# A change to a kernel

A Trainium2 kernel in raw Bass. Each change is traced through the code before it is run; then its result is given, and at the end why.

## The inputs

From the reference program:

~~~python
kernel_name = 'mk_adj_preln_d1_adj_r2_8ef8c2'
_drawn_inputs = setup_inputs
def setup_inputs(seed: int=0):
    np.random.seed(seed)
    _w = jnp.asarray
    def _rec_inputs():
        import jax
        import jax.numpy as jnp
        _gk = jax.random.key(seed)
        x = 7.22e-05 + 1 * jax.random.normal(jax.random.fold_in(_gk, 1), (32, 256, 128), jnp.float32)
        _a = jax.random.bernoulli(jax.random.fold_in(_gk, 2), 0.0078125, (32, 256, 256))
        _af = _a.astype(jnp.float32)
        adj = _af
        _nm = jnp.ones((32, 256), dtype=bool)
        nodemask = jnp.where(_nm, 1.0, 0.0).astype(jnp.float32)
        return (x, adj, nodemask)
    x, adj, nodemask = _rec_inputs()
    def _L0_gnn_setup():
        import jax, jax.numpy as jnp
        import numpy as np
        B, N, D, C, L = (64, 256, 128, 128, 5)
        EDGE_P = 0.02
        def _gru_cell(m, h, w_ih, w_hh, b_ih, b_hh):
            gi = m @ w_ih.T + b_ih
            gh = h @ w_hh.T + b_hh
            i_r, i_z, i_n = jnp.split(gi, 3, axis=-1)
            h_r, h_z, h_n = jnp.split(gh, 3, axis=-1)
            r = jax.nn.sigmoid(i_r + h_r)
            z = jax.nn.sigmoid(i_z + h_z)
            n = jnp.tanh(i_n + r * h_n)
            return (1.0 - z) * n + z * h
        key = jax.random.key(seed)
        ks = jax.random.split(key, 8)
        x = jax.random.normal(ks[0], (B, N, D), dtype=jnp.float32)
        adj = (jax.random.uniform(ks[1], (B, N, N)) < EDGE_P).astype(jnp.float32)
        mask = jnp.ones((B, N), dtype=jnp.float32)
        s = 1.0 / np.sqrt(C).astype(np.float32)
        weight = jax.random.uniform(ks[2], (L, C, C), minval=-s, maxval=s, dtype=jnp.float32)
        w_ih = jax.random.uniform(ks[3], (3 * C, C), minval=-s, maxval=s, dtype=jnp.float32)
        w_hh = jax.random.uniform(ks[4], (3 * C, C), minval=-s, maxval=s, dtype=jnp.float32)
        b_ih = jax.random.uniform(ks[5], (3 * C,), minval=-s, maxval=s, dtype=jnp.float32)
        b_hh = jax.random.uniform(ks[6], (3 * C,), minval=-s, maxval=s, dtype=jnp.float32)
        return dict(x=x, adj=adj, mask=mask, weight=weight, w_ih=w_ih, w_hh=w_hh, b_ih=b_ih, b_hh=b_hh)
    _L0_gnn_all = _L0_gnn_setup()
    _L0_gnn_in = {k: v for k, v in _L0_gnn_all.items() if k in ('weight', 'w_ih', 'w_hh', 'b_ih', 'b_hh')}
    del _L0_gnn_all
    return {'x': x, 'adj': adj, 'nodemask': nodemask, 'L0_gnn_weight': _L0_gnn_in['weight'], 'L0_gnn_w_ih': _L0_gnn_in['w_ih'], 'L0_gnn_w_hh': _L0_gnn_in['w_hh'], 'L0_gnn_b_ih': _L0_gnn_in['b_ih'], 'L0_gnn_b_hh': _L0_gnn_in['b_hh']}
def setup_inputs(seed=0):
    import zlib
    import numpy as np
    out = dict(_drawn_inputs(seed))
    spreads = {}
    factors = {}
    for name, (base, spread) in spreads.items():
        noise = np.random.default_rng([zlib.crc32(name.encode()), seed]).standard_normal(out[name].shape)
        drawn = base * np.exp(spread * noise) if base else spread * noise
        out[name] = jnp.asarray(drawn.astype(out[name].dtype))
    for name, factor in factors.items():
        out[name] = (out[name] * factor).astype(out[name].dtype)
    return out
~~~

## The kernel

This version passes the check below. Lines that stand in the diff are not repeated here, as marked.

~~~python
from contextlib import ExitStack
import concourse.bass as bass
from concourse import mybir
FP32 = mybir.dt.float32
FP16 = mybir.dt.float16
I32 = mybir.dt.int32
ALU = mybir.AluOpType
ACT = mybir.ActivationFunctionType
AX = mybir.AxisListType
B, N, D, L = 32, 256, 128, 5
G3 = 3 * D
PAIRS = B // 2
COLS = 2 * N
LOG_PAIRS = PAIRS.bit_length() - 1
CH = COLS // 128
STEPS = L * PAIRS
GP = 4
LOG_GP = GP.bit_length() - 1
GSTEPS = L * GP
GLAST = GSTEPS - GP
PREP = 4
STRETCHES = [(False, -PREP, 0)]
# ... lines 23 to 28 stand in the diff
S_AGG = S_H * S_A
S_V = 2.0 ** 14
def gnn_program(nc, x, adj, nodemask, weight, w_ih, w_hh, b_ih, b_hh, out):
    x_v = x.rearrange("(t b) (k q) d -> t q (b k) d", b=2, q=128)
    adj_v = adj.rearrange("(t b) (k q) j -> t q (b k) j", b=2, q=128)
    out_v = out.rearrange("(t b) (k q) d -> t q (b k) d", b=2, q=128)
    mask_v = nodemask.rearrange("b (k q) -> (b k) q", q=128)
    ctx = ExitStack()
    with ctx:
        def sb(name, shape, dt):
            return ctx.enter_context(nc.sbuf_tensor(name, shape, dt))
        def pb(name, shape, dt=FP32):
            return ctx.enter_context(nc.psum_tensor(name, shape, dt))
        def sem(name):
            return ctx.enter_context(nc.semaphore(name))
        xs = sb("xs", [128, PAIRS, CH, D], FP32)
        h = sb("h", [128, PAIRS, COLS], FP32)
        hT = sb("hT", [128, PAIRS, 2, COLS], FP16)
        hN = sb("hN", [128, PAIRS, 2, CH, D], FP16)
        A = sb("A", [128, PAIRS, CH, N], FP16)
        VT = sb("VT", [128, L, 2, G3], FP16)
        WT = sb("WT", [128, 2, G3], FP16)
        ident = sb("ident", [128, 128], FP32)
        ones_row = sb("ones_row", [1, 128], FP32)
        minus_half = sb("minus_half", [128, CH], FP32)
        rows = sb("rows", [70, 128], FP32)
        mask_t = sb("mask_t", [128, 2 * B], FP32)
        bias = sb("bias", [128, 6], FP32)
        bias_r = sb("bias_r", [128, 1], FP32)
        bias_z = sb("bias_z", [128, 1], FP32)
        bias_hn = sb("bias_hn", [128, 1], FP32)
        w_max = sb("w_max", [128, 3], FP32)
        warm = sb("warm", [1, 1], FP32)
        top = sb("top", [1, 8], FP32)
        scales = sb("scales", [128, 3], FP32)
        adj_in = [sb(f"adj_in{i}", [128, CH, N], FP32) for i in range(2)]
        stats = [sb(f"stats{i}", [128, CH, 6], FP32) for i in range(2)]
        moments = [sb(f"moments{i}", [128, CH, 2], FP32) for i in range(2)]
        var_s = [sb(f"var_s{i}", [128, CH], FP32) for i in range(2)]
        minus_mean = [sb(f"minus_mean{i}", [128, CH], FP32) for i in range(2)]
        rstd = [sb(f"rstd{i}", [128, CH], FP32) for i in range(2)]
        shift = [sb(f"shift{i}", [128, CH], FP32) for i in range(2)]
        h0 = [sb(f"h0{i}", [128, CH, D], FP32) for i in range(2)]
        agg = [sb(f"agg{i}", [128, 2, COLS], FP16) for i in range(2)]
        ru = [sb(f"ru{i}", [128, COLS], FP32) for i in range(2)]
        z = [sb(f"z{i}", [128, COLS], FP32) for i in range(2)]
        n = [sb(f"n{i}", [128, COLS], FP32) for i in range(2)]
        zh = [sb(f"zh{i}", [128, COLS], FP32) for i in range(2)]
        raw = h[:, GP:PAIRS, :].rearrange("p a c -> p (a c)")
        w_raw = raw[:, 0:L * D].rearrange("p (l e) -> p l e", l=L)
        ih_raw = raw[:, 640:1024].rearrange("p (g e) -> p g e", g=3)
        hh_raw = raw[:, 1024:1408].rearrange("p (g e) -> p g e", g=3)
        ihT = raw[:, 1408:1792]
        wlT = raw[:, 1792:2432].rearrange("p (l d) -> p l d", l=L)
        y = [adj_in[1][:, 2 * i:2 * i + 2, :].rearrange("p a c -> p (a c)") for i in range(2)]
        p_r = pb("p_r", [128, COLS])
        p_z = pb("p_z", [128, COLS])
        p_in = pb("p_in", [128, COLS])
        p_hn = pb("p_hn", [128, COLS])
# ... lines 88 to 93 stand in the diff
        s_adj_in = sem("adj_in_sem")
        s_out = [sem(f"out_sent{i}") for i in range(2)]
        s_pool_own = sem("pool_own")
        s_ident = sem("ident_ready")
        s_ones = sem("ones_ready")
        s_dve_own = sem("dve_own")
        s_pe_setup = sem("pe_setup")
        s_setup_used = sem("setup_used")
        s_whi = sem("weights_hi")
        s_weights = sem("weights_ready")
        s_scales = sem("scales_ready")
        s_bias = sem("bias_ready")
        s_stats_own = sem("stats_own")
        s_moments = sem("moments_ready")
        s_var = sem("var_ready")
        s_rstd = sem("rstd_ready")
        s_shift = sem("shift_ready")
        s_x0 = sem("h0_ready")
        s_h0hi = sem("h0_hi_ready")
        s_h0lo = sem("h0_lo_ready")
        s_ht0 = sem("hT0_ready")
        s_h0 = sem("h0_in_h")
        s_a = sem("a_ready")
        s_agg = sem("agg_done")
        s_agghi = sem("agg_hi_ready")
        s_agglo = sem("agg_lo_ready")
        s_pr = sem("p_r_done")
        s_pz = sem("p_z_done")
        s_pin = sem("p_in_done")
        s_r = sem("r_ready")
        s_z = sem("z_ready")
        s_t = sem("t_ready")
        s_u = sem("u_ready")
        s_n = sem("n_ready")
        s_v = sem("v_own")
        s_zh = sem("zh_ready")
        s_hnew = sem("h_new_ready")
        s_hi = sem("hi_ready")
        s_lo = sem("lo_ready")
        s_hn = [sem(f"hN_ready{i}") for i in range(2)]
        s_ty = sem("ty_done")
# ... lines 135 to 140 stand in the diff
            if isinstance(count, int) and count <= 0:
                return
            eng.wait_ge(s, count)
        def group(k):
            return k // GSTEPS
        def slot(s, k):
            return (s & (GP - 1)) + GP * group(k)
        def half(s):
            return s >> 1
# ... lines 150 to 156 stand in the diff
            return s - GLAST * (group(k) + 1)
        def first(k):
            return real(k) and k % GSTEPS < GP
        def prepared(s, k, stage):
            if -PREP + stage <= k < GP - PREP + stage:
                return s + PREP - stage, (k + PREP - stage) % 2
            start = GSTEPS * group(k) + GP
            if k >= 0 and start <= k < STEPS - GSTEPS and k % GP == stage:
                return ((s - start) >> LOG_GP) + GP * (group(k) + 1), 0
            return None
        def before(q):
            return q - 1 if isinstance(q, int) and q < GP else q
        def run(eng, step):
            for loop, a, b in STRETCHES:
                if loop:
                    with eng.Fori(a // GP, b // GP) as i:
                        for k in range(GP):
                            step(i * GP + k, a + k)
                else:
                    for s in range(a, b):
                        step(s, s)
        @block.sync
        def _(sp):
            def pair_of(q):
                return nc.s_assert_within(q, 0, PAIRS - 1, skip_runtime_bounds_check_because="the loops end there")
            def slot_of(s, k):
                if isinstance(s, int):
                    return slot(s, k)
                return pair_of(s - (s >> LOG_GP) * GP + GP * group(k))
            def to_nodes(pair):
                return sp.dma_start_transpose(hN[:, pair, :, :, :].rearrange("p t c d -> p (t c) d"),
                                              hT[:, pair, :, :].rearrange("p t c -> p (t c)"))
            def to_features(pair):
                return sp.dma_start_transpose(hT[:, pair, :, :].rearrange("p t (c q) -> p (t c) q", c=CH),
                                              hN[:, pair, :, :, :].rearrange("p t c d -> p (t c d)"))
            def load_adj(q, w):
                wait(sp, s_adj_in, 16 * q)
                wait(sp, s_a, before(q))
                sp.dma_start(adj_in[w][:, :, :], adj_v[pair_of(q)]).then_inc(s_adj_in, 16)
            def load_x(q):
                wait(sp, s_x_in[1], 16 * (q - 2))
                sp.dma_start(xs[:, pair_of(q), :, :], x_v[pair_of(q)]).then_inc(s_x_in[1], 16)
            def first_parts(s, k):
                if p := prepared(s, k, 2):
                    q, _ = p
                    wait(sp, s_h0lo, q + 1)
                    wait(sp, s_ht0, 16 * q)
                    to_features(pair_of(q)).then_inc(s_ht0, 16)
            def step(s, k):
                if k >= 0 and (p := prepared(s, k, 0)):
                    load_adj(*p)
                    if GP <= k < STEPS - GSTEPS - GP:
                        load_x(p[0] + 1)
                first_parts(s, k)
                if split(k - 1):
                    o, w = s - 1, (k - 1) % 2
                    wait(sp, s_lo, o + 1)
                    wait(sp, s_hn[w], 16 * half(o))
                    to_nodes(slot_of(o, k - 1)).then_inc(s_hn[w], 16)
                if -PREP + 1 < k < 0 and (p := prepared(s, k, 0)):
# ... lines 217 to 228 stand in the diff
            load_adj(0, 0)
            sp.wait_ge(s_x_in[1], 16)
            sp.dma_start(xs[:, 2:GP, :, :].rearrange("q t c d -> q (t c) d"),
                         x_v[2:GP].rearrange("t q c d -> q (t c) d")).then_inc(s_x_in[1], 16)
            load_adj(1, 1)
            run(sp, step)
            for w in range(2):
                sp.wait_ge(s_out[w], 16 * (PAIRS // 2))
        @block.tensor
        def _(pe):
            def setup(k):
                if k == -PREP:
                    pe.wait_ge(s_ident, 1)
                    pe.wait_ge(s_w_in[0], 16)
                    for g in range(3):
                        t = nc.tensor.transpose(p_r[:, g * D:(g + 1) * D], ih_raw[:, g, :], ident[:, :])
                    t.then_inc(s_pe_setup, 1)
                    pe.wait_ge(s_w_in[2], 16)
                    for l in range(L):
                        bank = p_z if l < 4 else p_in
                        c = (l % 4) * D
                        t = nc.tensor.transpose(bank[:, c:c + D], w_raw[:, l, :], ident[:, :])
                    t.then_inc(s_pe_setup, 1)
                    pe.wait_ge(s_w_in[1], 16)
                    for g in range(3):
                        nc.tensor.transpose(p_hn[:, g * D:(g + 1) * D], hh_raw[:, g, :], ident[:, :])
                if k == -PREP + 1:
                    pe.wait_ge(s_dve_own, OWN_MAX)
                    for i in range(3):
# ... lines 258 to 265 stand in the diff
                    nc.tensor.matmul(p_s[:, 384:387], ones_row[0:1, :], top[0:1, 0:3], start=True, stop=True
                                     ).then_inc(s_pe_setup, 1)
                if k == -PREP + 2:
                    pe.wait_ge(s_small_in, 48)
# ... lines 270 to 280 stand in the diff
                    return
                a, w = s + 1, (k + 1) % 2
                pair = slot(a, k + 1)
                if first(k + 1):
                    wait(pe, s_h0lo, pair + 1)
                    wait(pe, s_a, pair + 1)
                    if k + 1 == 1:
                        pe.wait_ge(s_weights, 1)
                else:
                    wait(pe, s_hn[w], 16 * (half(a - GP) + 1))
                wait(pe, s_agglo, a - 1)
                for b in range(2):
                    for m in range(4):
                        hf, part = m // 2, m % 2
                        t = nc.tensor.matmul(p_agg[w][:, b * N:(b + 1) * N], hN[:, pair, part, 2 * b + hf, :],
                                             A[:, pair, 2 * b + hf, :], start=(m == 0), stop=(m == 3))
                t.then_inc(s_agg, 1)
# ... lines 298 to 312 stand in the diff
                    hi, lo = hT[:, pair, 0, :], hT[:, pair, 1, :]
                    ahi, alo = agg[k % 2][:, 0, :], agg[k % 2][:, 1, :]
                    def products(bank, gate, table, data, start, stop):
                        c = gate * D
                        nc.tensor.matmul(bank[:, :], table[:, 0, c:c + D], data[0], start=start, stop=False)
                        nc.tensor.matmul(bank[:, :], table[:, 0, c:c + D], data[1], start=False, stop=False)
                        return nc.tensor.matmul(bank[:, :], table[:, 1, c:c + D], data[0], start=False, stop=stop)
                    V = VT[:, layer, :, :]
                    if k == 0:
                        pe.wait_ge(s_weights, 1)
                    if k == GP:
                        pe.wait_ge(s_weights, L)
                    if first(k):
                        wait(pe, s_ht0, 16 * (pair + 1))
                    wait(pe, s_t, s)
                    products(p_hn, 2, WT, (hi, lo), True, True)
                    wait(pe, s_r, s)
                    products(p_r, 0, WT, (hi, lo), True, False)
                    wait(pe, s_agglo, s + 1)
                    products(p_r, 0, V, (ahi, alo), False, True).then_inc(s_pr, 1)
                    aggregate(s, k)
                    wait(pe, s_z, s)
                    products(p_z, 1, WT, (hi, lo), True, False)
                    products(p_z, 1, V, (ahi, alo), False, True).then_inc(s_pz, 1)
                    setup(k)
                    if k == 0:
                        pe.wait_ge(s_weights, 2)
                    wait(pe, s_u, s)
                    products(p_in, 2, V, (ahi, alo), True, True).then_inc(s_pin, 1)
# ... lines 342 to 347 stand in the diff
                    act.dma_start(hh_raw, w_hh.rearrange("(g f) e -> f g e", g=3)).then_inc(s_w_in[1], 16)
                    act.wait_ge(s_ones, 1)
                    nc.scalar.activation(warm[:, :], ones_row[0:1, 0:1], ACT.Sigmoid)
# ... lines 351 to 372 stand in the diff
                    if part == 0:
                        wait(act, s_shift, q + 1)
                        wait(act, s_h0lo, before(q))
                    for c in range(2 * part, 2 * part + 2):
                        t = nc.scalar.activation(h0[w][:, c, :], xs[:, q, c, :], ACT.Relu,
                                                 bias=shift[w][:, c:c + 1], scale=rstd[w][:, c:c + 1])
                    if part == 1:
                        t.then_inc(s_x0, 1)
            def step(s, k):
                if k < 0:
                    setup(k)
                if real(k - 1):
                    o = s - 1
                    wait(act, s_u, o + 1)
                    nc.scalar.activation(n[(k - 1) % 2][:, :], ru[(k - 1) % 2][:, :], ACT.Tanh,
                                         bias=bias[:, 2:3], scale=scales[:, 2:3]).then_inc(s_n, 1)
                if p := prepared(s, k, 2):
                    q, w = p
                    wait(act, s_x0, q + 1)
# ... lines 392 to 397 stand in the diff
                    nc.scalar.activation(ru[k % 2][:, :], p_r[:, :], ACT.Sigmoid, bias=bias_r[:, :],
                                         scale=scales[:, 2:3]).then_inc(s_r, 1)
                if real(k + 1):
                    a, w = s + 1, (k + 1) % 2
                    wait(act, s_agg, a + 1)
# ... lines 403 to 411 stand in the diff
                    wait(act, s_hnew, o + 1)
                    nc.scalar.activation(hT[:, pair, 0, :], h[:, pair, :], ACT.Copy).then_inc(s_hi, 1)
                if real(k):
                    wait(act, s_pz, s + 1)
                    wait(act, s_hnew, s - 1)
                    nc.scalar.activation(z[k % 2][:, :], p_z[:, :], ACT.Sigmoid, bias=bias_z[:, :],
                                         scale=scales[:, 2:3]).then_inc(s_z, 1)
                if k >= 0:
# ... lines 420 to 425 stand in the diff
            own = [0]
            def chained(ins):
                own[0] += 1
                ins.then_inc(s_dve_own, 1)
                dve.wait_ge(s_dve_own, own[0])
            def setup(k):
                if k == -PREP:
                    dve.wait_ge(s_w_in[0], 16)
                    nc.vector.tensor_reduce(w_max[:, 0:1], ih_raw, AX.XY, ALU.max, apply_absolute_value=True)
                    dve.wait_ge(s_w_in[2], 16)
                    nc.vector.tensor_reduce(w_max[:, 1:2], w_raw, AX.XY, ALU.max, apply_absolute_value=True)
                    dve.wait_ge(s_w_in[1], 16)
                    chained(nc.vector.tensor_reduce(w_max[:, 2:3], hh_raw, AX.XY, ALU.max, apply_absolute_value=True))
                    assert own[0] == OWN_MAX
                if k == -PREP + 1:
                    dve.wait_ge(s_pe_setup, 3)
                    chained(nc.vector.tensor_reduce(top[:, 4:7], p_s[0:1, 0:384].rearrange("p (i c) -> p i c", i=3),
                                                    AX.X, ALU.max))
                    chained(nc.vector.tensor_scalar(top[:, 4:5], top[:, 4:5], float(D), top[:, 5:6],
                                                    ALU.mult, ALU.mult))
                    chained(nc.vector.tensor_tensor(top[:, 3:4], top[:, 4:5], top[:, 6:7], ALU.max))
                    chained(nc.vector.tensor_scalar(top[:, 3:4].bitcast(I32), top[:, 3:4].bitcast(I32), 0x7F800000,
                                                    None, ALU.bitwise_and))
                    chained(nc.vector.tensor_scalar(top[:, 3:4], top[:, 3:4], 2.0 ** -60, 2.0 ** 100,
                                                    ALU.max, ALU.min))
                    chained(nc.vector.reciprocal(top[:, 7:8], top[:, 3:4]))
                    nc.vector.tensor_scalar(top[:, 2:3], top[:, 3:4], 1.0 / (S_V * S_AGG), None, ALU.mult)
                    nc.vector.tensor_scalar(top[:, 1:2], top[:, 7:8], S_V * S_AGG / S_H, None, ALU.mult)
                    chained(nc.vector.tensor_scalar(top[:, 0:1], top[:, 7:8], S_V, None, ALU.mult))
# ... lines 455 to 463 stand in the diff
                    nc.vector.tensor_tensor(bias_z[:, :], bias[:, 1:2], bias[:, 4:5], ALU.add)
                    nc.vector.tensor_scalar(bias_hn[:, :], bias[:, 5:6], scales[:, 0:1], S_AGG, ALU.mult, ALU.mult
                                            ).then_inc(s_bias, 1)
# ... lines 467 to 473 stand in the diff
                    o, w = s - 3, (k - 3) % 2
                    e = end_count(o, k - 3)
                    wait(dve, s_hn[w], 16 * (half(o) + 1))
                    wait(dve, s_out[w], 16 * half(e))
# ... lines 478 to 498 stand in the diff
                    for c in range(CH):
                        t = nc.vector.bn_aggr(moments[w][:, c, :], stats[w][:, c, :])
                    t.then_inc(s_moments, 1)
                    wait(dve, s_moments, q + 1)
                    wait(dve, s_shift, before(q))
                    nc.vector.tensor_scalar(var_s[w][:, :], moments[w][:, :, 1], EPS, 1.0 / S_H ** 2,
                                            ALU.add, ALU.mult)
                    nc.vector.tensor_scalar(minus_mean[w][:, :], moments[w][:, :, 0], -1.0, None, ALU.mult
                                            ).then_inc(s_var, 1)
            def adjacency_tile(s, k):
                if p := prepared(s, k, 1 if k < GP else 2):
                    q, w = p
                    wait(dve, s_adj_in, 16 * (q + 1))
                    nc.vector.tensor_scalar(A[:, q, :, :], adj_in[w][:, :, :], 0.0, S_A,
                                            ALU.not_equal, ALU.mult).then_inc(s_a, 1)
            def step(s, k):
                if real(k - 1):
                    o, w = s - 1, (k - 1) % 2
# ... lines 517 to 528 stand in the diff
                        dve.wait_ge(s_x_in[0], 16)
                    else:
                        wait(dve, s_x_in[1], 16 * min(q, 2) if k <= 0 else 16 * (q - 1))
                    for c in range(CH):
# ... lines 533 to 538 stand in the diff
                    setup(k)
                result_parts(s, k)
                if real(k - 1):
                    o, w = s - 1, (k - 1) % 2
                    wait(dve, s_n, o + 1)
                    nc.vector.scalar_tensor_tensor(n[w][:, :], z[w][:, :], 1.0, n[w][:, :],
                                                   ALU.subtract, ALU.mult).then_inc(s_v, 1)
                if k >= 0:
                    moments_of(s, k)
                masked(s, k)
                if k <= 0:
                    setup(k)
# ... lines 551 to 557 stand in the diff
                    wait(dve, s_v, o + 1)
# ... lines 559 to 564 stand in the diff
                                                   ALU.add, ALU.mult).then_inc(s_t, 1)
                if real(k + 1):
                    a, w = s + 1, (k + 1) % 2
                    wait(dve, s_agghi, a + 1)
                    nc.vector.tensor_tensor(agg[w][:, 1, :], p_agg[w][:, :], agg[w][:, 0, :], ALU.subtract
                                            ).then_inc(s_agglo, 1)
                if k >= 0:
                    adjacency_tile(s, k)
                if p := prepared(s, k, 3):
                    q, _ = p
                    wait(dve, s_ht0, 16 * (q + 1))
                    nc.vector.tensor_tensor(h[:, q, :], hT[:, q, 0, :], hT[:, q, 1, :], ALU.add).then_inc(s_h0, 1)
            nc.vector.memset(ones_row[:, :], 1.0).then_inc(s_ones, 1)
            run(dve, step)
        @block.gpsimd
        def _(pool):
            nc.gpsimd.memset(minus_half[:, :], -0.5)
            nc.gpsimd.memset(ident[:, :], 0.0).then_inc(s_pool_own, 1)
            pool.wait_ge(s_pool_own, 1)
            nc.gpsimd.affine_select(out=ident[:, :], in_=ident[:, :], compare_op=ALU.not_equal, fill=1.0, base=0,
                                    pattern=[[-1, 128]], channel_multiplier=1).then_inc(s_ident, 1)
            def step(s, k):
                if p := prepared(s, k, 2):
                    q, w = p
                    wait(pool, s_h0hi, q + 1)
                    nc.gpsimd.tensor_tensor(hN[:, q, 1, :, :], h0[w][:, :, :], hN[:, q, 0, :, :], ALU.subtract
                                            ).then_inc(s_h0lo, 1)
                if p := prepared(s, k, 0):
                    q, w = p
                    wait(pool, s_var, q + 1)
                    wait(pool, s_x0, before(q))
                    nc.gpsimd.tensor_tensor(rstd[w][:, :], var_s[w][:, :], minus_half[:, :], ALU.pow
                                            ).then_inc(s_rstd, 1)
# ... lines 598 to 604 stand in the diff
                                            ALU.add).then_inc(s_y, 1)
                if split(k - 1):
                    o = s - 1
                    pair = slot(o, k - 1)
                    wait(pool, s_hi, o + 1)
                    nc.gpsimd.tensor_tensor(hT[:, pair, 1, :], h[:, pair, :], hT[:, pair, 0, :], ALU.subtract
                                            ).then_inc(s_lo, 1)
                if real(k):
                    if first(k):
                        wait(pool, s_h0, slot(s, k) + 1)
                    wait(pool, s_z, s + 1)
                    wait(pool, s_hnew, s - 1)
                    nc.gpsimd.tensor_tensor(zh[k % 2][:, :], z[k % 2][:, :], h[:, slot(s, k), :], ALU.mult
                                            ).then_inc(s_zh, 1)
            run(pool, step)
_INS = ["x", "adj", "nodemask", "L0_gnn_weight", "L0_gnn_w_ih", "L0_gnn_w_hh", "L0_gnn_b_ih", "L0_gnn_b_hh"]
def kernel(**inputs):
    import numpy as _np
    import concourse.bacc as _bacc
    from concourse import mybir as _mybir
    from concourse.bass_utils import run_bass_kernel_spmd as _run
    nc = _bacc.Bacc("TRN2", target_bir_lowering=False, num_devices=1)
    arrays, args = {}, []
    for name in _INS:
        a = _np.ascontiguousarray(inputs[name])
        arrays[f"in_{name}"] = a
        args.append(nc.dram_tensor(f"in_{name}", a.shape, _mybir.dt.from_np(a.dtype), kind="ExternalInput").ap())
    args.append(nc.dram_tensor("out_0", (B, N, D), FP32, kind="ExternalOutput").ap())
    gnn_program(nc, *args)
    return _run(nc, [arrays], core_ids=[0]).results[0]["out_0"]
~~~

## The check

Each version is built for the chip and then run in the instruction-level simulator with its race detector on. The run must end, and the outputs must be finite and agree with the reference within bounds. A version can fail by a data race, a semaphore race, a deadlock, NaN or inf, wrong values, a read of memory that it has not written, or a refusal by the build. The simulator fills memory that was never written with NaN and refuses most reads of bytes that still belong to an earlier tile.

## Change 1, to the kernel above

~~~diff
--- before.py
+++ after.py
@@ -23,6 +23,7 @@
 for _g in range(0, STEPS, GSTEPS):
     STRETCHES += [(False, _g, _g + GP), (True, _g + GP, _g + GLAST), (False, _g + GLAST, _g + GSTEPS)]
 STRETCHES += [(False, STEPS, STEPS + 3)]
+DIRECT = 2
 EPS = 1e-5
 S_H = 256.0
 S_A = 1.0 / 16.0
@@ -88,6 +89,7 @@
         p_agg = [pb(f"p_agg{i}", [128, COLS]) for i in range(2)]
         p_y = pb("p_y", [128, COLS])
         p_s = pb("p_s", [128, COLS])
+        p_v = [p_agg[1][:, 0:G3], p_in[:, 0:G3], p_y[:, 0:G3], p_s[:, COLS - G3:COLS], p_y[:, 0:G3]]
         s_small_in = sem("small_in")
         s_w_in = [sem(f"w_in{i}") for i in range(3)]
         s_x_in = [sem(f"x_in{i}") for i in range(2)]
@@ -135,6 +137,7 @@
         s_ysum = sem("y_summed")
         s_ym = sem("y_masked")
         s_y = sem("y_ready")
+        s_yd = sem("y_direct_ready")
         block = ctx.enter_context(nc.Block())
         OWN_MAX, OWN_TOP = 1, 8
         def wait(eng, s, count):
@@ -150,7 +153,9 @@
         def real(k):
             return 0 <= k < STEPS
         def split(k):
-            return real(k) and k < STEPS - 1
+            return real(k) and k < STEPS - DIRECT
+        def direct(k):
+            return STEPS - DIRECT <= k < STEPS
         def end(k):
             return real(k) and k % GSTEPS >= GLAST
         def end_count(s, k):
@@ -217,12 +222,16 @@
                     load_adj(*p)
                 if k == 0:
                     load_x(GP)
-                if end(k - 3):
+                if end(k - 3) and split(k - 3):
                     o, w = s - 3, (k - 3) % 2
                     e = end_count(o, k - 3)
                     wait(sp, s_y, e + 1)
                     sp.dma_start(out_v[slot_of(o, k - 3)], y[w].rearrange("p (c d) -> p c d", c=CH)
                                  ).then_inc(s_out[w], 16)
+                if direct(k - 2):
+                    o, w = k - 2, k % 2
+                    wait(sp, s_yd, o - (STEPS - DIRECT) + 1)
+                    sp.dma_start(out_v[slot(o, o)], y[w].rearrange("p (c d) -> p c d", c=CH)).then_inc(s_out[w], 16)
             sp.dma_start(xs[:, 0, :, :], x_v[0]).then_inc(s_x_in[0], 16)
             sp.dma_start(w_raw, weight.rearrange("l d e -> d l e")).then_inc(s_w_in[2], 16)
             sp.dma_start(xs[:, 1, :, :], x_v[1]).then_inc(s_x_in[1], 16)
@@ -258,8 +267,8 @@
                         t = nc.tensor.transpose(p_s[0:1, i * 128:(i + 1) * 128], w_max[:, i:i + 1], ident[:, :])
                     t.then_inc(s_pe_setup, 1)
                     pe.wait_ge(s_setup_used, 1)
-                    for l, bank in ((0, p_agg[1]), (1, p_in)):
-                        nc.tensor.matmul(bank[:, 0:G3], wlT[:, l, :], ihT[:, :], start=True, stop=True
+                    for l in range(3):
+                        nc.tensor.matmul(p_v[l], wlT[:, l, :], ihT[:, :], start=True, stop=True
                                          ).then_inc(s_pe_setup, 1)
                     pe.wait_ge(s_ones, 1)
                     pe.wait_ge(s_dve_own, OWN_TOP)
@@ -270,11 +279,9 @@
                     pe.wait_ge(s_scales, 1)
                     nc.tensor.transpose(p_s[:, 0:70], rows[:, :], ident[0:70, 0:70]
                                         ).then_inc(s_pe_setup, 1)
-                if 0 <= k < L - 2:
-                    l = k + 2
-                    wait(pe, s_weights, l)
-                    wait(pe, s_bias, 1)
-                    nc.tensor.matmul(p_s[:, 0:G3], wlT[:, l, :], ihT[:, :], start=True, stop=True
+                if k == 2:
+                    pe.wait_ge(s_weights, 3)
+                    nc.tensor.matmul(p_v[4], wlT[:, 4, :], ihT[:, :], start=True, stop=True
                                      ).then_inc(s_pe_setup, 1)
             def aggregate(s, k):
                 if not real(k + 1):
@@ -298,15 +305,20 @@
             def step(s, k):
                 if k < 0:
                     setup(k)
-                if k == STEPS + 1:
-                    o = STEPS - 1
+                if direct(k - 2):
+                    o = k - 2
                     wait(pe, s_hnew, o + 1)
+                    wait(pe, s_yd, o - (STEPS - DIRECT))
                     for c in range(CH):
                         t = nc.tensor.transpose(p_y[:, c * 128:(c + 1) * 128],
                                                 h[:, slot(o, o), c * 128:(c + 1) * 128], ident[:, :])
                     t.then_inc(s_ty, 1)
                 if k < 0:
                     aggregate(s, k)
+                if k == -1:
+                    pe.wait_ge(s_scales, 1)
+                    nc.tensor.matmul(p_v[3], wlT[:, 3, :], ihT[:, :], start=True, stop=True
+                                     ).then_inc(s_pe_setup, 1)
                 if real(k):
                     layer = (s - GSTEPS * group(k)) >> LOG_GP
                     pair = slot(s, k)
@@ -342,6 +354,9 @@
             run(pe, step)
         @block.scalar
         def _(act):
+            def hi_part(l, product):
+                act.wait_ge(s_pe_setup, product)
+                nc.scalar.activation(VT[:, l, 0, :], p_v[l], ACT.Copy, scale=scales[:, 0:1]).then_inc(s_whi, 1)
             def setup(k):
                 if k == -PREP:
                     act.dma_start(ih_raw, w_ih.rearrange("(g f) e -> f g e", g=3)).then_inc(s_w_in[0], 16)
@@ -351,22 +366,12 @@
                     act.dma_start(rows[0:64, :], mask_v).then_inc(s_small_in, 16)
                     act.dma_start(rows[64:67, :], b_ih.rearrange("(g f) -> g f", g=3)).then_inc(s_small_in, 16)
                     act.dma_start(rows[67:70, :], b_hh.rearrange("(g f) -> g f", g=3)).then_inc(s_small_in, 16)
-                    act.wait_ge(s_pe_setup, 1)
-                    nc.scalar.activation(ihT[:, :], p_r[:, 0:G3], ACT.Copy)
-                    act.wait_ge(s_pe_setup, 2)
-                    nc.scalar.activation(wlT[:, 0:4, :].rearrange("p l d -> p (l d)"), p_z[:, :], ACT.Copy)
-                    nc.scalar.activation(wlT[:, 4, :], p_in[:, 0:D], ACT.Copy).then_inc(s_setup_used, 1)
-                if k == -PREP + 3:
+                if k == -PREP + 2:
                     act.wait_ge(s_scales, 1)
                     nc.scalar.activation(WT[:, 0, :], p_hn[:, 0:G3], ACT.Copy, scale=scales[:, 1:2])
-                    act.wait_ge(s_pe_setup, 4)
-                    nc.scalar.activation(VT[:, 0, 0, :], p_agg[1][:, 0:G3], ACT.Copy, scale=scales[:, 0:1]
-                                         ).then_inc(s_whi, 1)
-                if 0 <= k < L - 2:
-                    l = k + 2
-                    act.wait_ge(s_pe_setup, 6 + l)
-                    nc.scalar.activation(VT[:, l, 0, :], p_s[:, 0:G3], ACT.Copy, scale=scales[:, 0:1]
-                                         ).then_inc(s_whi, 1)
+                    hi_part(0, 4)
+                if k == 2:
+                    hi_part(4, 10)
             def first_state(s, k, part):
                 if p := prepared(s, k, 0 if part == 0 and k >= GP else 1):
                     q, w = p
@@ -392,6 +397,8 @@
                     nc.scalar.activation(hN[:, q, 0, :, :], h0[w][:, :, :], ACT.Copy).then_inc(s_h0hi, 1)
                 if real(k):
                     if k == 0:
+                        hi_part(2, 6)
+                        hi_part(3, 9)
                         act.wait_ge(s_bias, 1)
                     wait(act, s_pr, s + 1)
                     wait(act, s_n, s - 1)
@@ -403,9 +410,7 @@
                     wait(act, s_pin, a - 1)
                     nc.scalar.activation(agg[w][:, 0, :], p_agg[w][:, :], ACT.Copy).then_inc(s_agghi, 1)
                 if k == -PREP + 3:
-                    act.wait_ge(s_pe_setup, 5)
-                    nc.scalar.activation(VT[:, 1, 0, :], p_in[:, 0:G3], ACT.Copy, scale=scales[:, 0:1]
-                                         ).then_inc(s_whi, 1)
+                    hi_part(1, 5)
                 if split(k - 1):
                     o = s - 1
                     pair = slot(o, k - 1)
@@ -420,6 +425,12 @@
                     setup(k)
                 first_state(s, k, 0)
                 first_state(s, k, 1)
+                if k == -PREP + 1:
+                    act.wait_ge(s_pe_setup, 1)
+                    nc.scalar.activation(ihT[:, :], p_r[:, 0:G3], ACT.Copy)
+                    act.wait_ge(s_pe_setup, 2)
+                    nc.scalar.activation(wlT[:, 0:4, :].rearrange("p l d -> p (l d)"), p_z[:, :], ACT.Copy)
+                    nc.scalar.activation(wlT[:, 4, :], p_in[:, 0:D], ACT.Copy).then_inc(s_setup_used, 1)
             run(act, step)
         @block.vector
         def _(dve):
@@ -455,9 +466,9 @@
                     assert own[0] == OWN_TOP
                 if k == 0:
                     dve.wait_ge(s_whi, 2)
-                    nc.vector.scalar_tensor_tensor(VT[:, 1, 1, :], p_in[:, 0:G3], scales[:, 0:1], VT[:, 1, 0, :],
+                    nc.vector.scalar_tensor_tensor(VT[:, 1, 1, :], p_v[1], scales[:, 0:1], VT[:, 1, 0, :],
                                                    ALU.mult, ALU.subtract).then_inc(s_weights, 1)
-                    dve.wait_ge(s_pe_setup, 7)
+                    dve.wait_ge(s_pe_setup, 8)
                     nc.vector.tensor_scalar(mask_t[:, :], p_s[:, 0:64], 1.0 / S_H, None, ALU.mult)
                     chained(nc.vector.tensor_copy(bias[:, :], p_s[:, 64:70]))
                     nc.vector.tensor_tensor(bias_r[:, :], bias[:, 0:1], bias[:, 3:4], ALU.add)
@@ -467,7 +478,7 @@
                 if 1 <= k < L - 1:
                     l = k + 1
                     dve.wait_ge(s_whi, 1 + l)
-                    nc.vector.scalar_tensor_tensor(VT[:, l, 1, :], p_s[:, 0:G3], scales[:, 0:1], VT[:, l, 0, :],
+                    nc.vector.scalar_tensor_tensor(VT[:, l, 1, :], p_v[l], scales[:, 0:1], VT[:, l, 0, :],
                                                    ALU.mult, ALU.subtract).then_inc(s_weights, 1)
             def result_parts(s, k):
                 if end(k - 3) and split(k - 3):
@@ -478,21 +489,24 @@
                     parts = hN[:, slot(o, k - 3), :, :, :].rearrange("p t c d -> p t (c d)")
                     nc.vector.tensor_tensor(y[w], parts[:, 0, :], parts[:, 1, :], ALU.add).then_inc(s_ysum, 1)
             def masked(s, k):
-                if not end(k - 3):
-                    return
-                o, w = s - 3, (k - 3) % 2
-                e = end_count(o, k - 3)
-                if split(k - 3):
-                    result = y[w]
-                    wait(dve, s_ysum, e + 1)
-                else:
-                    result = p_y[:, :]
-                    wait(dve, s_ty, 1)
-                    wait(dve, s_out[w], 16 * half(e))
-                nc.vector.tensor_tensor(y[w].rearrange("p (c d) -> p c d", c=CH),
-                                        result.rearrange("p (c d) -> p c d", c=CH),
-                                        mask_t[:, bass.ds(slot(o, k - 3) * CH, CH)].unsqueeze(2)
-                                        .to_broadcast([128, CH, D]), ALU.mult).then_inc(s_ym, 1)
+                if end(k - 3) and split(k - 3):
+                    o, w = s - 3, (k - 3) % 2
+                    wait(dve, s_ysum, end_count(o, k - 3) + 1)
+                    y_chunks = y[w].rearrange("p (c d) -> p c d", c=CH)
+                    nc.vector.tensor_tensor(y_chunks, y_chunks,
+                                            mask_t[:, bass.ds(slot(o, k - 3) * CH, CH)].unsqueeze(2)
+                                            .to_broadcast([128, CH, D]), ALU.mult).then_inc(s_ym, 1)
+            def direct_result(k):
+                if direct(k - 2):
+                    o, w = k - 2, k % 2
+                    pair = slot(o, o)
+                    wait(dve, s_ty, o - (STEPS - DIRECT) + 1)
+                    wait(dve, s_out[w], 16 * half(end_count(o, o)))
+                    for c in range(CH):
+                        m = pair * CH + c
+                        t = nc.vector.scalar_tensor_tensor(y[w][:, c * D:(c + 1) * D], p_y[:, c * D:(c + 1) * D],
+                                                           mask_t[:, m:m + 1], xs[:, pair, c, :], ALU.mult, ALU.add)
+                    t.then_inc(s_yd, 1)
             def moments_of(s, k):
                 if p := prepared(s, k, 0):
                     q, w = p
@@ -517,12 +531,6 @@
                     wait(dve, s_pin, o + 1)
                     wait(dve, s_t, o + 1)
                     nc.vector.tensor_tensor(ru[w][:, :], ru[w][:, :], p_in[:, :], ALU.add).then_inc(s_u, 1)
-                if k == -PREP + 3:
-                    dve.wait_ge(s_whi, 1)
-                    nc.vector.scalar_tensor_tensor(WT[:, 1, :], p_hn[:, 0:G3], scales[:, 1:2], WT[:, 0, :],
-                                                   ALU.mult, ALU.subtract)
-                    nc.vector.scalar_tensor_tensor(VT[:, 0, 1, :], p_agg[1][:, 0:G3], scales[:, 0:1], VT[:, 0, 0, :],
-                                                   ALU.mult, ALU.subtract).then_inc(s_weights, 1)
                 if p := prepared(s, k, 0):
                     q, w = p
                     if k == -PREP:
@@ -533,6 +541,12 @@
                         t = nc.vector.bn_stats(stats[w][:, c, :], xs[:, q, c, :])
                     t.then_inc(s_stats_own, 1)
                     wait(dve, s_stats_own, q + 1)
+                if k == -PREP + 2:
+                    dve.wait_ge(s_whi, 1)
+                    nc.vector.scalar_tensor_tensor(WT[:, 1, :], p_hn[:, 0:G3], scales[:, 1:2], WT[:, 0, :],
+                                                   ALU.mult, ALU.subtract)
+                    nc.vector.scalar_tensor_tensor(VT[:, 0, 1, :], p_v[0], scales[:, 0:1], VT[:, 0, 0, :],
+                                                   ALU.mult, ALU.subtract).then_inc(s_weights, 1)
                 if k < 0:
                     moments_of(s, k)
                 if k > 0:
@@ -551,7 +565,7 @@
                 if k < 0:
                     adjacency_tile(s, k)
                 if k == -PREP + 1:
-                    dve.wait_ge(s_pe_setup, 6)
+                    dve.wait_ge(s_pe_setup, 7)
                     nc.vector.tensor_copy(scales[:, :], p_s[:, 384:387]).then_inc(s_scales, 1)
                 if real(k - 1):
                     o, w = s - 1, (k - 1) % 2
@@ -559,6 +573,7 @@
                     wait(dve, s_zh, o + 1)
                     nc.vector.scalar_tensor_tensor(h[:, slot(o, k - 1), :], n[w][:, :], -S_H, zh[w][:, :],
                                                    ALU.mult, ALU.add).then_inc(s_hnew, 1)
+                direct_result(k)
                 if real(k):
                     wait(dve, s_r, s + 1)
                     nc.vector.scalar_tensor_tensor(ru[k % 2][:, :], p_hn[:, :], bias_hn[:, :], ru[k % 2][:, :],
@@ -598,7 +613,7 @@
                     wait(pool, s_rstd, q + 1)
                     nc.gpsimd.tensor_tensor(shift[w][:, :], minus_mean[w][:, :], rstd[w][:, :], ALU.mult
                                             ).then_inc(s_shift, 1)
-                if end(k - 3):
+                if end(k - 3) and split(k - 3):
                     o, w = s - 3, (k - 3) % 2
                     wait(pool, s_ym, end_count(o, k - 3) + 1)
                     nc.gpsimd.tensor_tensor(y[w], y[w], xs[:, slot(o, k - 3), :, :].rearrange("p c d -> p (c d)"),
~~~

### Trace

1. Hunks in order.
- `DIRECT = 2`; `p_v` table: `p_agg[1]`, `p_in`, `p_y`, `p_s[:, 128:512]`, `p_y`; semaphore `s_yd`.
- `split(k)` now means k < 78; `direct(k)` is k = 78, 79.
- SP: node-path stores only for `split(k - 3)`; direct stores at steps 80 and 81.
- PE: products 0..2 at k=-3, product 3 at k=-1, product 4 at k=2; direct transposes into `p_y`.
- ACT: `hi_part`; the `ihT`/`wlT` copies go to the end of step -3; high parts 0 (k=-2), 1 (k=-1), 2 and 3 (k=0), 4 (k=2).
- DVE: new waits 7 and 8 on `s_pe_setup`; low parts of `WT` and `VT[0]` at k=-2; `masked` split; `direct_result` added.
- Pool: final add only for split steps.

2. `s_pe_setup` recount, all increments from PE. Step -4 gives 1 and 2. Step -3 gives 3 (transposes of `w_max`), 4, 5, 6 (products 0, 1, 2), 7 (scales). Step -2 gives 8 (`rows`). Step -1 gives 9 (product 3), step 2 gives 10. Users: `hi_part(0, 4)`, `(1, 5)`, `(2, 6)`, `(3, 9)`, `(4, 10)`; DVE 7 for `scales`, 8 for mask and bias. All agree.

3. `s_whi` order on ACT: part 0 at -2, part 1 at -1, parts 2 and 3 at 0, part 4 at 2. DVE waits 1 at -2, 2 at 0, then `1 + l`: 3 for l=2, 4 for l=3, 5 for l=4. `s_weights` reaches 1, 2, 3, 4, 5 at DVE steps -2, 0, 1, 2, 3. PE's `wait_ge(s_weights, L)` at k=4 is met.

4. Does moving the copies to the end of ACT step -3 close a cycle? ACT first does `first_state` for q=0, needing `s_shift` 1. That comes from Pool after DVE `moments_of` at step -4, which does not need PE. PE step -3 sends 3, then waits `s_setup_used` 1. ACT needs only 1 and 2, from PE step -4. DVE needs 3, then makes seven chained increments: 1 + 7 = 8 = `OWN_TOP`. PE sends 7, DVE copies `scales`. No cycle.

5. Step -2: ACT waits `s_scales` 1, set at DVE step -3. It reads `p_hn` and `p_agg[1]`. DVE does `bn_stats` for q=2, then waits `s_whi` 1. ACT does not wait on DVE's later part of step -2 before that increment. DVE reads `scales` after ACT observed `s_scales`, so its own copy has completed. PE overwrites `p_hn` at k=0 after `wait_ge(s_weights, 1)`, and `p_agg[1]` in `aggregate(0)` after the same count. Ordered.

6. Bank `p_in`: it holds the transpose of weight 4 until `s_setup_used`; product 1 follows that wait. The gate write at k=0 follows `wait_ge(s_weights, 2)`. Bank `p_y`: product 2 is read by ACT (`s_whi` 3) and by DVE at k=1 (`s_weights` 3), and PE waits 3 before product 4. Product 4 is read by DVE at k=3, long before step 80. Closed by `pe.wait_ge(s_weights, 3)` for product 4 and by `pe.wait_ge(s_weights, L)` at k=4 for step 80.

7. Can product 4 at k=2 find its inputs overwritten? `ihT` is raw 1408:1792, in `h` pairs 6 and 7. `wlT[4]` is raw 2304:2432, in pair 8. The first `h[:, 4]` write is at k=7 on DVE, after its wait for `s_whi` 5 at k=3, which follows product 4. Safe.

8. Cycle around k=2? PE's `setup(2)` follows the `p_z` product and needs DVE step 1, which needs `s_whi` 3 from ACT step 0. ACT's `hi_part(4, 10)` runs in the late setup of step 2, after its `s_pz` wait. DVE step 3 waits `s_pin` 3, then `s_whi` 5. PE's `p_in` product follows `setup(2)` without a need for ACT's part 4. It proceeds.

9. Bank `p_s`. Product 3 writes columns 128:512, the mask and bias data lie in 0:70. Does the write destroy them? Bytes are disjoint; the Trainium skill's PSUM page says the first matmul of a group clears bits over the bank, not data. The scale columns 384:387 are overwritten only after `wait_ge(s_scales, 1)`. Values hold.

10. Is the bank itself shared at one time? DVE reads `p_s[:, 0:64]` and `64:70` after `wait_ge(s_pe_setup, 8)`, not 9. PE's product 3 waits only for `s_scales`; the earlier `wait(pe, s_bias, 1)` is gone. The PSUM page says a TensorE write and a VectorE read of one bank and quadrant collide whatever the columns. But DVE first waits `s_whi` 2. ACT sends that after `wait(act, s_agg, 1)`, an activation over 512 columns and `hi_part(1)` over 384. PE issues product 3 right behind `aggregate(-1)`, whose completion gave `s_agg` 1. DVE then also has a low part over 384 columns before its mask read. Product 3 has a lead of well over a microsecond by the engine formulas. No semaphore orders its end, yet an overlap is unlikely.

11. ACT's `hi_part(3, 9)` reads `p_s[:, 128:512]` and may meet DVE's read of 0:70. The page counts reads against reads as collisions. Before it ACT runs four `first_state` activations, the `hN` copy and part 2. DVE meanwhile waits `s_ht0` 16 and adds `h[:, 0]` before setup(0), so closeness is possible. There is no byte conflict. This remains a bank-level exposure.

12. The end. Step 80: `direct(78)`, w=0, pair 14. Step 81: `direct(79)`, w=1, pair 15. PE waits `s_hnew` 79 and `s_yd` 0, then 80 and 1. DVE waits `s_ty` 1, then 2. DVE step 80 produces `s_hnew` 80 before `direct_result(80)`, and PE step 80 needs only 79. No cycle.

13. Buffers `y`: e is 78-64=14 and 79-64=15; both waits are `16 * 7` = 112. Even stores e=0..12 are seven; odd stores e=1..13 are seven, the last issued by SP at step 80 before its direct store. Final counts are 128 each, which SP awaits. Pool's last add is for o=77 and precedes that store.

14. Values: `p_y * mask_t[:, m:m + 1] + xs[:, pair, c, :]` with m = pair·4 + c matches `(b k)`. `mask_t` carries 1/S_H, as before. Only one tensor input is in PSUM. Output is SBUF fp32, legal.

15. Narrowed `split`: o=78 no longer gets `s_hi`, `s_lo` or `to_nodes`. DVE step 80 for o=77 waits `s_hn[1]` at 16·39; odd o from 1 to 77 gives 39. Layer 4 covers k=76..79 in group 3, so no later aggregate needs pair 14. Steps inside loops never meet `direct(k - 2)`, since the last looped k is 67.

16. Weighing: counts, buffer reuse, final stores and values close. The riskiest new access is product 3 in `p_s` beside the mask data; disjoint columns and `pe.wait_ge(s_scales, 1)` close it by bytes, and the `s_agg` to `s_whi` chain keeps it apart in time. The residual risk is a bank conflict reported under B. The forecast is a pass with that reservation.

Verdict before the run: it passes the check (chance of passing: 69 in 100).

### Result

The version failed with a data race.

~~~text
PsumBankConflict: PSUM bank conflict (core 0): DVE READ(p_s) and the earlier PE WRITE(p_s) both use PSUM bank 7, partitions 0-31, and nothing orders them: the earlier instruction is PE instruction #28 and engine DVE is only synchronized with PE instructions through #27.
Prior Instruction I-855 :  PE Matmult wait:S[scales_ready]>=1 out=[dt.float32@p_s_set+128:[[512, 128], [1, 384]]] in=[dt.float32@h_set+3456:[[8192, 128], [1, 384]], dt.float32@h_set+4224:[[8192, 128], [1, 128]]] start_tensor_calc=True stop_tensor_calc=True tile_size=(128, 128) tile_position=(0, 0)  update:S[pe_setup]++1
Current Instruction I-4357 : DVE TensorScalarPtr wait:S[pe_setup]>=8 out=[dt.float32@mask_t_set:[[64, 128], [1, 64]]] in=[dt.float32@p_s_set:[[512, 128], [1, 64]], 0.00390625] op0=AluOpType.mult reverse0=False op1=AluOpType.bypass reverse1=False apply_transpose=False is_tensor_scalar_addr=False is_scalar_tensor_tensor=False is_tensor_tensor_scan=False negate_second_output=False 
~~~

## Trying a fix

Step 10 found it: PE instruction #28 is product 3 in `p_s`, while DVE's `mask_t` read waits for `s_pe_setup` 8 and is synchronized only through #27. The wait must be 9. Step 11's ACT read needs `s_bias` before `hi_part(3, 9)`.

~~~diff
--- before.py
+++ after.py
@@ -399,6 +399,6 @@
                     if k == 0:
                         hi_part(2, 6)
+                        act.wait_ge(s_bias, 1)
                         hi_part(3, 9)
-                        act.wait_ge(s_bias, 1)
                     wait(act, s_pr, s + 1)
                     wait(act, s_n, s - 1)
@@ -469,5 +469,5 @@
                     nc.vector.scalar_tensor_tensor(VT[:, 1, 1, :], p_v[1], scales[:, 0:1], VT[:, 1, 0, :],
                                                    ALU.mult, ALU.subtract).then_inc(s_weights, 1)
-                    dve.wait_ge(s_pe_setup, 8)
+                    dve.wait_ge(s_pe_setup, 9)
                     nc.vector.tensor_scalar(mask_t[:, :], p_s[:, 0:64], 1.0 / S_H, None, ALU.mult)
                     chained(nc.vector.tensor_copy(bias[:, :], p_s[:, 64:70]))
~~~

Count 9 comes from product 3 itself, so both mask and bias reads follow its write. ACT's read of `p_s` then follows both through `s_bias`. PE sends 9 at step -1 without needing DVE step 0, and `s_bias` needs only `s_whi` 2, so no cycle appears. DVE takes `s_whi` 4 at step 2. The remaining risk is a fault in the new final steps that this stop hid; a pass is likely. Chance of passing: 88 in 100.

The patched version passed the check.

The pass confirms the order that `dve.wait_ge(s_pe_setup, 9)` supplies; the patched version was not run on a chip. It cures the fault. "The wait must be 9" is too strong: product 3 could wait for `s_bias`. `s_bias` also needs count 9, not "only `s_whi` 2". The need for the `hi_part(3, 9)` swap was not tested alone.

## Why change 1 failed

The Trainium skill's PSUM page gives the rule: a TensorE write and a VectorE read at once in one bank and quadrant collide whatever the columns; the run ends with error 1004 and the read mostly gets wrong data. Before the change, `wait(pe, s_bias, 1)` held the later products back until the DVE had read mask and bias. In the failing version a chip is exposed whenever the two overlap; how often they would was not measured.

The trace in hindsight. Step 10 found the exact pair and the lost wait, then set it aside: "No semaphore orders its end, yet an overlap is unlikely." It treated a lead "well over a microsecond" as if it were an order, although the check includes a race detector. Step 16 repeats the error with "close it by bytes"; step 9's disjoint columns keep the stored bytes from being overwritten, but do not protect a read that collides in the bank.

Step 11's second exposure, ACT's `hi_part(3, 9)` read of `p_s` against the DVE mask and bias reads, is also unordered in the failing version, and the message does not name it. The patched version orders it by taking `act.wait_ge(s_bias, 1)` first. The counts in steps 2, 3, 13 and 15 recount correctly.

To carry over. Two accesses by different engines to one PSUM bank and quadrant, reads included, need an order one way or the other. When a matmul is moved or its wait dropped, check that the other engine waits for a count that covers the matmul, or that the matmul waits for a count that covers the other engine's access. Disjoint columns and an estimated time lead do not order the two.
